# A change to a kernel

A Trainium2 kernel in raw Bass. Each change is traced through the code before it is run; then its result is given, and at the end why.

## The inputs

From the reference program:

~~~python
kernel_name = 'mk_seq_postln_d1_jaxref_r8_07f90b'
~~~

The reference program's inputs, by name, type and shape:

~~~text
L0_attn_x: float32 [16, 256, 128]
L0_attn_Wq: float32 [128, 128]
L0_attn_Wk: float32 [128, 128]
L0_attn_Wv: float32 [128, 128]
L0_attn_Wo: float32 [128, 128]
L0_attn_W_gamma: float32 [2, 64]
L0_attn_b_gamma: float32 [2, 64]
L0_attn_W_lambda: float32 [2, 64]
L0_attn_b_lambda: float32 [2, 64]
L0_ffn_w_gate: float32 [352, 128]
L0_ffn_w_up: float32 [352, 128]
L0_ffn_w_down: float32 [128, 352]
~~~

## The kernel

This version passes the check below. Parts that the changes do not touch are left out, as marked.

~~~python
from contextlib import ExitStack
import concourse.bass as bass
from concourse import mybir
ALU = mybir.AluOpType
ACT = mybir.ActivationFunctionType
AX = mybir.AxisListType
F32 = mybir.dt.float32
I32 = mybir.dt.int32
P = 128
BATCH, T, D = 16, 256, 128
H, DK = 2, 64
FF = 352
BLK = 16
TILES = BATCH * T // P
GT = 4
GW = GT * P
GROUPS = TILES // GT
SEQ = GW // T
PT = 2
PAIRS = TILES // PT
CH = [(0, P), (P, P), (2 * P, FF - 2 * P)]
FB = FF // BLK
DB = D // BLK
HW = PT * FF
NW = HW + PT * D
HB = HW // BLK
NB = NW // BLK
LN_EPS = 1e-5
NORM_MAX = 1e12
LOG_GAIN = 2.0 ** 20
LOG_FLOOR = 2.0 ** -62
EXP_BITS = 0x7F800000
ROUND_GAIN = 1.5 * 2.0 ** 22
SIXTH = (1.0 + 2.0 ** -22) / 6.0
SCALE_MIN = 1e-12
MID = P // 2 - 1
MARKS = 2 * GT
SPAN_MAX = 64.0
def postln_block(nc, xT_d, x_d, wqkv_d, wo_d, gates_d, wg_d, wu_d, wd_d, const_d, out_d):
    ctx = ExitStack()
    with ctx:
        def sb(name, shape, dt=F32):
            return ctx.enter_context(nc.sbuf_tensor(name, shape, dt))
        def sem(name):
            return ctx.enter_context(nc.semaphore(name))
        wqkv = sb("wqkv", [P, 3, P])
        wo = sb("wo", [P, P])
        gates = sb("gates", [P, 4])
        neg_gates = sb("neg_gates", [P, 4])
        consts = sb("consts", [P, 3, P])
        ident, head_ones, causal = consts[:, 0, :], consts[:, 1, :], consts[:, 2, :]
        ones = sb("ones", [P, T])
        log_floor = sb("log_floor", [P, 1])
        norm_bias = sb("norm_bias", [P, 1])
        zero = sb("zero", [P, 1])
        half = sb("half", [P, GT])
        eps = sb("eps", [P, GT])
        w_raw = sb("w_raw", [P, 9, P])
        w_q = sb("w_q", [P, 9, P])
        w_t = sb("w_t", [P, 9, P])
        w_c = sb("w_c", [P, 9, P])
        w_scale = sb("w_scale", [P, 9 * DB])
        w_inv = sb("w_inv", [P, 9 * DB])
        w_pad = sb("w_pad", [P, 9 * DB])
        wgT = sb("wgT", [P, FF])
        wuT = sb("wuT", [P, FF])
        wdT = sb("wdT", [P, 3, P])
        xT = sb("xT", [P, GROUPS, GW])
        x = sb("x", [P, TILES, P])
        x1 = x
        q_sb = sb("q_sb", [P, 2, GW])
        v_sb = sb("v_sb", [P, 2, GW])
        k_sq = sb("k_sq", [P, GW])
        ss_log = sb("ss_log", [P, GW])
        k_rn = sb("k_rn", [P, GW])
        kn = sb("kn", [P, 2, GW])
        e_lam = sb("e_lam", [P, GW])
        e_gam = sb("e_gam", [P, GW])
        one_plus = sb("one_plus", [P, GW])
        inv_rho = sb("inv_rho", [P, GW])
        log_inv = sb("log_inv", [P, GW])
        rho = sb("rho", [P, GW])
        cum = sb("cum", [P, GW])
        cent = sb("cent", [P, GW])
        gap = sb("gap", [P, SEQ])
        marks = sb("marks", [P, GROUPS * MARKS])
        spans = sb("spans", [P, GROUPS * MARKS])
        reach = sb("reach", [P, 3])
        reach_gain = sb("reach_gain", [P, 3])
        abs_gates = sb("abs_gates", [P, 4])
        gate_reach = sb("gate_reach", [P, 2])
        far = sb("far", [P, 1])
        y_sum = sb("y_sum", [P, GW])
        row_sel = sb("row_sel", [P, P])
        fold = sb("fold", [P, DK])
        too_far = sb("too_far", [1, 1], I32)
        anchor = sb("anchor", [P, SEQ])
        grow = sb("grow", [P, GW])
        fall = sb("fall", [P, 2, GW])
        wr = sb("wr", [P, GW])
        u_sb = sb("u_sb", [P, 2, SEQ, 3, P])
        uT = sb("uT", [P, 2, SEQ, 3, P])
        a_sb = sb("a_sb", [P, 2, 2 * SEQ, 3, P])
        yT = sb("yT", [P, 2, GW])
        res = sb("res", [P, 2, GT, P])
        stats = sb("stats", [P, GT, 6])
        mv = sb("mv", [P, 2, GT, 2])
        var_eps = sb("var_eps", [P, 2, GT])
        rstd = sb("rstd", [P, 2, GT])
        shifted = sb("shifted", [P, 2, GT, P])
        block_max = sb("block_max", [P, NB])
        block_scale = sb("block_scale", [P, 2, NB])
        block_inv = sb("block_inv", [P, NB])
        b_norm = sb("b_norm", [P, 2, NW])
        b_magic = sb("b_magic", [P, 2, NW])
        b_sum = sb("b_sum", [P, 2, NW])
        b_exp = b_sum
        b_round = sb("b_round", [P, 2, NW])
        b_q = sb("b_q", [P, 2, NW])
        xqT = sb("xqT", [P, 2, PT, P])
        silu = sb("silu", [P, 2, PT, FF])
        hidden = sb("hidden", [P, PT * FF])
        hqT = sb("hqT", [P, 2, 3, PT, P])
        res2 = sb("res2", [P, 2, PT, P])
        stats2 = sb("stats2", [P, PT, 6])
        mv2 = sb("mv2", [P, 2, PT, 2])
        var_eps2 = sb("var_eps2", [P, 2, PT])
        rstd2 = sb("rstd2", [P, 2, PT])
        shift2 = sb("shift2", [P, 2, PT])
        y_out = sb("y_out", [P, 2, PT, P])
        ps = ctx.enter_context(nc.psum_tensor("ps", [P, 8, 512], F32))
        ps_k, ps_q, ps_v = ps[:, 0, :], ps[:, 1, :], ps[:, 2, :]
        ps_ss = ps_q
        ps_u = [ps[:, 3, 0:3 * P], ps[:, 4, 0:3 * P]]
        ps_y = ps[:, 3, :]
        ps_o = ps[:, 4, :]
        ps_a = [ps[:, b, 0:3 * P] for b in (5, 6, 7, 2)]
        ps_g, ps_up = ps[:, 0:2, 0:FF], ps[:, 2:4, 0:FF]
        ps_ht = ps[:, 4:6, :]
        ps_xt = ps[:, 6, 0:PT * P]
        ps_dn = ps[:, 7, 0:PT * P]
        names = """loaded_w loaded_c loaded_x0 loaded_x1 loaded_xr loaded_xtok loaded_ffn pads setup
            k_proj q_proj v_proj k_summed scored u_turned y_summed o_proj
            q_copied k_squared ss_logged k_rnormed lam_exp gam_exp inv_logged rho_done fall_done grow_done
            anchored crossed u_copied
            k_normed plus_one inv_done cum_done centred gapped written u_grown u_moved v_copied masked y_done
            res_done stat_done agg_done eps_added rstd_done shifted x1_done
            w_amax w_sc w_pd w_iv w_nrm w_ex w_cc w_sum w_rnd w_qd w_turned w_copied
            x_turned x_copied gate_up siluted hidden amaxed scaled padded inverted
            normed exp_cut magic summed rounded quantised h_turned h_copied down
            res2_done stat2_done agg2_done eps2_added rstd2_done shift2_done normed2
            stored_a stored_b
            marked spanned reached gate_reached judged counted far_known
# ... lines 154 to 156 left out
        S = {n: sem(n) for n in names}
        first_run = {}
        def after(eng, name, count):
            if isinstance(count, int) and count <= 0:
                return
            eng.wait_ge(S[name], count + first_run.get(name, 0))
        def cols(buf, p):
            return buf[:, p, :]
        def blocks(ap):
            return ap.rearrange("p (b k) -> p b k", k=BLK)
        def over_blocks(scales):
            n = scales.shape[-1]
            return scales.unsqueeze(2).to_broadcast([P, n, BLK])
        def attention_steps(eng, step):
            for j in range(4):
                step(j, j % 2, j // 2)
            with eng.Fori(2, GROUPS // 2) as i:
                step(2 * i, 0, i)
                step(2 * i + 1, 1, i)
            for j in range(GROUPS, GROUPS + 2):
                step(j, j % 2, j // 2)
        def live(j, lag):
            return not isinstance(j, int) or lag <= j < GROUPS + lag
        def ffn_steps(eng, step):
            for j in range(8):
                step(j, j % 2, j // 2)
            with eng.Fori(4, PAIRS // 2) as i:
                step(2 * i, 0, i)
                step(2 * i + 1, 1, i)
            for j in range(PAIRS, PAIRS + 6):
                step(j, j % 2, j // 2)
        def live2(j, lag):
            return not isinstance(j, int) or lag <= j < PAIRS + lag
        def batch(j):
            return (0 if live2(j, 2) else HW), (NW if live2(j, 0) else HW)
        def second_run(eng, step):
            first_run.update({"x_turned": PAIRS, "x_copied": PAIRS, "gate_up": 2 * PAIRS, "siluted": PAIRS,
                              "hidden": PAIRS, "amaxed": 2 * PAIRS, "scaled": PAIRS + 2, "padded": PAIRS + 2,
                              "inverted": PAIRS + 2, "normed": 2 * PAIRS, "exp_cut": PAIRS + 2,
                              "magic": PAIRS + 2, "summed": PAIRS + 2, "rounded": PAIRS + 2,
                              "quantised": PAIRS + 2, "h_turned": PAIRS, "h_copied": 2 * PAIRS, "down": PAIRS,
                              "res2_done": PAIRS, "stat2_done": PAIRS, "agg2_done": PAIRS, "eps2_added": PAIRS,
                              "rstd2_done": PAIRS, "shift2_done": PAIRS, "normed2": PAIRS,
                              "stored_a": 8 * PAIRS, "stored_b": 8 * PAIRS})
            ffn_steps(eng, step)
            first_run.clear()
        def if_too_far(eng):
            eng.wait_ge(S["far_known"], 1)
            return eng.If(eng.value_load(too_far[0:1, 0:1]) > 0)
        def rounding(j):
            return not isinstance(j, int) or 0 <= j < PAIRS + 2
# ... lines 208 to 224 left out
            def step(j, p, i):
                if not live2(j, 6):
                    return
                g = j - 6
                after(sp, "normed2", g + 1)
                dst = out_d[bass.ts(g, PT * P), :].rearrange("(t p) d -> p t d", p=P)
                sp.dma_start(dst, y_out[:, p]).then_inc(S[("stored_a", "stored_b")[p]], 16)
# ... lines 232 to 240 left out
        def _(pe):
            pe.wait_ge(S["loaded_w"], 48)
            pe.wait_ge(S["loaded_c"], 16)
            def scores(g, p, s):
                after(pe, "v_copied", g + 1)
                after(pe, "q_copied", g + 1)
                for hd in range(H):
                    n, rows = H * s + hd, slice(DK * hd, DK * hd + DK)
                    after(pe, "crossed", 4 * (g - 1) + n + 1)
                    pe.matmul(ps_a[n][:, 0:2 * P], v_sb[rows, p, s * T:s * T + P],
                              q_sb[rows, p, s * T:(s + 1) * T], start=True, stop=True)
                for hd in range(H):
                    n, rows = H * s + hd, slice(DK * hd, DK * hd + DK)
                    pe.matmul(ps_a[n][:, 2 * P:3 * P], v_sb[rows, p, s * T + P:(s + 1) * T],
                              q_sb[rows, p, s * T + P:(s + 1) * T], start=True, stop=True).then_inc(S["scored"], 1)
            def step(j, p, i):
                o = p ^ 1
# ... lines 258 to 363 left out
            with if_too_far(pe):
                pe.wait_ge(S["slow_x"], 16)
                with pe.Fori(0, GROUPS) as g:
# ... lines 367 to 369 left out
                    pe.matmul(ps[:, 1, :], wqkv[:, 0, :], rhs, start=True, stop=True)
                    pe.matmul(ps[:, 2, :], wqkv[:, 2, :], rhs, start=True, stop=True).then_inc(S["slow_proj"], 1)
                    pe.wait_ge(S["slow_sq"], g + 1)
                    pe.matmul(ps[:, 3, :], head_ones, k_sq[:, :], start=True, stop=True).then_inc(S["slow_ss"], 1)
                    with pe.Fori(0, DK) as n:
                        pe.wait_ge(S["slow_sel"], g * DK + n + 1)
                        pe.wait_ge(S["slow_prod"], g * DK + n + 1)
                        pe.matmul(ps[:, 4, :], row_sel[:, :], v_sb[:, 0, :], start=True, stop=True)
                        pe.matmul(ps[:, 5, :], row_sel[:, :], q_sb[:, 0, :], start=True, stop=True).then_inc(S["slow_rows"], 1)
                    pe.wait_ge(S["slow_y"], g + 1)
                    for t in range(GT):
                        mm = pe.matmul(ps[:, 6, t * P:(t + 1) * P], yT[:, 0, t * P:(t + 1) * P], wo[:, :],
                                       start=True, stop=True, skip_group_check=True)
                    mm.then_inc(S["slow_out"], 1)
                pe.wait_ge(S["slow_x1"], GROUPS + 1)
                second_run(pe, step2)
        @block.scalar
        def _(act):
            nc.scalar.preload_act_table_set("natural_log_exp_and_others")
            act.wait_ge(S["loaded_w"], 48)
            act.wait_ge(S["setup"], 1)
            def cross(g, p, units):
                for n in units:
                    after(act, "masked", 4 * g + n + 1)
                    nc.scalar.copy(a_sb[:, p, n, 1, :], ps_a[n][:, P:2 * P]).then_inc(S["crossed"], 1)
            def step(j, p, i):
                o = p ^ 1
                if live(j, 1):
                    g = j - 1
                    after(act, "q_proj", g + 1)
                    after(act, "scored", 4 * (g - 1))
                    nc.scalar.copy(cols(q_sb, o), ps_q).then_inc(S["q_copied"], 1)
                    after(act, "k_normed", g + 1)
                    after(act, "plus_one", g)
                    nc.scalar.activation(e_lam[:, :], cols(kn, o), ACT.Exp, scale=gates[:, 0:1],
                                         bias=gates[:, 1:2]).then_inc(S["lam_exp"], 1)
                    after(act, "inv_done", g)
                    nc.scalar.activation(e_gam[:, :], cols(kn, o), ACT.Exp, scale=neg_gates[:, 2:3],
                                         bias=neg_gates[:, 3:4]).then_inc(S["gam_exp"], 1)
                    after(act, "inv_done", g + 1)
                    after(act, "cum_done", 2 * g)
                    nc.scalar.activation(log_inv[:, :], inv_rho[:, :], ACT.Ln, bias=zero[:, 0:1]).then_inc(S["inv_logged"], 1)
                    after(act, "inv_logged", g + 1)
                    after(act, "written", g)
                    nc.scalar.activation(rho[:, :], log_inv[:, :], ACT.Exp, scale=-1.0,
                                         bias=zero[:, 0:1]).then_inc(S["rho_done"], 1)
                    after(act, "y_summed", g - 1)
                    cross(g, o, (0, 1))
                if live(j, 0):
                    after(act, "k_proj", j + 1)
                    after(act, "k_summed", j)
                    nc.scalar.activation(k_sq[:, :], ps_k, ACT.Square).then_inc(S["k_squared"], 1)
                if live(j, 1):
                    after(act, "centred", g + 1)
                    after(act, "u_grown", g)
                    nc.scalar.activation(grow[:, :], cent[:, :], ACT.Exp, bias=zero[:, 0:1]).then_inc(S["grow_done"], 1)
                    after(act, "gapped", g + 1)
                    after(act, "u_moved", g)
                    nc.scalar.activation(anchor[:, :], gap[:, :], ACT.Exp, bias=zero[:, 0:1]).then_inc(S["anchored"], 1)
                    after(act, "y_done", g - 1)
                    nc.scalar.activation(cols(fall, o), cent[:, :], ACT.Exp, scale=-1.0,
                                         bias=zero[:, 0:1]).then_inc(S["fall_done"], 1)
                    cross(g, o, (2, 3))
                if live(j, 0):
                    g = j
                    after(act, "k_summed", g + 1)
                    nc.scalar.activation(ss_log[:, :], ps_ss, ACT.Ln, scale=LOG_GAIN,
                                         bias=log_floor[:, 0:1]).then_inc(S["ss_logged"], 1)
                    after(act, "ss_logged", g + 1)
                    after(act, "k_normed", g)
                    nc.scalar.activation(k_rn[:, :], ss_log[:, :], ACT.Exp, scale=-0.5,
                                         bias=norm_bias[:, 0:1]).then_inc(S["k_rnormed"], 1)
                if live(j, 1):
                    g = j - 1
                    after(act, "y_summed", g - 1)
                    for s in range(SEQ):
                        after(act, "u_turned", 2 * g + s + 1)
                        nc.scalar.copy(uT[:, o, s].rearrange("p b t -> p (b t)"), ps_u[s]).then_inc(S["u_copied"], 1)
            attention_steps(act, step)
            act.wait_ge(S["w_turned"], 1)
            nc.scalar.copy(wgT[:, :], ps[:, 4, 0:FF]).then_inc(S["w_copied"], 1)
            nc.scalar.copy(wuT[:, :], ps[:, 5, 0:FF]).then_inc(S["w_copied"], 1)
            def step2(j, p, i):
                o = p ^ 1
                if live2(j, 2):
                    g = j - 2
                    after(act, "x_turned", g + 1)
                    after(act, "gate_up", 2 * (g - 1))
                    nc.scalar.copy(xqT[:, p].rearrange("p t k -> p (t k)"), ps_xt).then_inc(S["x_copied"], 1)
                if live2(j, 4):
                    g = j - 4
                    after(act, "h_turned", g + 1)
                    after(act, "down", g - 1)
                    nc.scalar.copy(hqT[:, p, 0:2].rearrange("p c t k -> p (c t k)"), ps_ht[:, 0, :]).then_inc(S["h_copied"], 1)
                    rows = CH[2][1]
                    nc.scalar.copy(hqT[0:rows, p, 2].rearrange("p t k -> p (t k)"),
                                   ps_ht[0:rows, 1, 0:PT * P]).then_inc(S["h_copied"], 1)
                if live2(j, 2):
                    g = j - 2
                    after(act, "gate_up", 2 * g + 1)
                    after(act, "hidden", g - 1)
                    nc.scalar.activation(silu[:, p], ps_g, ACT.Silu).then_inc(S["siluted"], 1)
                if live2(j, 6):
                    g = j - 6
                    after(act, "shift2_done", g + 1)
                    after(act, ("stored_a", "stored_b")[p], 16 * (i - 3))
                    for t in range(PT):
                        last = nc.scalar.activation(y_out[:, p, t, :], res2[:, p, t, :], ACT.Identity,
                                                    scale=rstd2[:, p, t:t + 1], bias=shift2[:, p, t:t + 1])
                    last.then_inc(S["normed2"], 1)
            ffn_steps(act, step2)
            with if_too_far(act):
                nc.scalar.preload_act_table_set("natural_log_exp_and_others")
                with act.Fori(0, GROUPS) as g:
                    act.wait_ge(S["slow_proj"], g + 1)
                    nc.scalar.activation(k_sq[:, :], ps[:, 0, :], ACT.Square).then_inc(S["slow_sq"], 1)
                    nc.scalar.copy(q_sb[:, 0, :], ps[:, 1, :])
                    act.wait_ge(S["slow_ss"], g + 1)
                    nc.scalar.activation(ss_log[:, :], ps[:, 3, :], ACT.Ln, scale=LOG_GAIN,
                                         bias=log_floor[:, 0:1]).then_inc(S["slow_log"], 1)
                    act.wait_ge(S["slow_log"], g + 1)
                    nc.scalar.activation(k_rn[:, :], ss_log[:, :], ACT.Exp, scale=-0.5,
                                         bias=norm_bias[:, 0:1]).then_inc(S["slow_rn"], 1)
                    act.wait_ge(S["slow_kn"], g + 1)
                    nc.scalar.activation(e_lam[:, :], kn[:, 0, :], ACT.Exp, scale=gates[:, 0:1], bias=gates[:, 1:2])
                    nc.scalar.activation(e_gam[:, :], kn[:, 0, :], ACT.Exp, scale=neg_gates[:, 2:3],
                                         bias=neg_gates[:, 3:4]).then_inc(S["slow_exp"], 1)
                act.wait_ge(S["slow_x1"], GROUPS + 1)
                second_run(act, step2)
        @block.vector
        def _(dve):
            v = nc.vector
            v.memset(w_raw[64:P, 2, :], 0.0)
            v.memset(w_raw[64:P, 5, :], 0.0)
            v.memset(w_raw[:, 8, FF - 2 * P:P], 0.0).then_inc(S["pads"], 1)
            v.memset(ones[:, :], 1.0)
            v.memset(log_floor[:, :], LOG_FLOOR)
            v.memset(norm_bias[:, :], 10.0 * 0.6931471805599453)
            v.memset(zero[:, :], 0.0)
            v.memset(half[:, :], -0.5)
            v.memset(eps[:, :], LN_EPS)
            v.memset(reach_gain[:, 0:1], 1.0)
            v.memset(reach_gain[:, 1:2], 0.8)
            v.memset(reach_gain[:, 2:3], SPAN_MAX / 10.0)
            dve.wait_ge(S["loaded_w"], 48)
            v.tensor_scalar(neg_gates[:, :], gates[:, :], -1.0, None, ALU.mult).then_inc(S["setup"], 1)
            dve.wait_ge(S["setup"], 1)
            dve.wait_ge(S["loaded_c"], 16)
            def quantise_weights():
                dve.wait_ge(S["loaded_ffn"], 80)
                raw = w_raw[:, :, :].rearrange("p c k -> p (c k)")
                qn = w_q[:, :, :].rearrange("p c k -> p (c k)")
                tt = w_t[:, :, :].rearrange("p c k -> p (c k)")
                cc = w_c[:, :, :].rearrange("p c k -> p (c k)")
                v.tensor_reduce(w_pad[:, :], blocks(raw), AX.X, ALU.max, apply_absolute_value=True).then_inc(S["w_amax"], 1)
                dve.wait_ge(S["w_amax"], 1)
                v.tensor_scalar(w_scale[:, :], w_pad[:, :], 1.0 / 6.0, SCALE_MIN, ALU.mult, ALU.max).then_inc(S["w_sc"], 1)
                v.tensor_scalar(w_pad[:, :], w_pad[:, :], SIXTH, SCALE_MIN, ALU.mult, ALU.max).then_inc(S["w_pd"], 1)
                dve.wait_ge(S["w_pd"], 1)
                v.reciprocal(w_inv[:, :], w_pad[:, :]).then_inc(S["w_iv"], 1)
                dve.wait_ge(S["w_iv"], 1)
                v.tensor_tensor(blocks(raw), blocks(raw), over_blocks(w_inv[:, :]), ALU.mult).then_inc(S["w_nrm"], 1)
                dve.wait_ge(S["w_nrm"], 1)
                v.tensor_scalar(tt.bitcast(I32), raw.bitcast(I32), EXP_BITS, None, ALU.bitwise_and).then_inc(S["w_ex"], 1)
                dve.wait_ge(S["w_ex"], 1)
                v.tensor_scalar(cc, tt, ROUND_GAIN, ROUND_GAIN, ALU.mult, ALU.max).then_inc(S["w_cc"], 1)
                dve.wait_ge(S["w_cc"], 1)
                v.tensor_tensor(tt, cc, raw, ALU.add).then_inc(S["w_sum"], 1)
                dve.wait_ge(S["w_sum"], 1)
                v.tensor_tensor(raw, tt, cc, ALU.subtract).then_inc(S["w_rnd"], 1)
                dve.wait_ge(S["w_rnd"], 1)
                dve.wait_ge(S["w_sc"], 1)
                v.tensor_tensor(blocks(qn), blocks(raw), over_blocks(w_scale[:, :]), ALU.mult).then_inc(S["w_qd"], 1)
            def judge_reach():
                dve.wait_ge(S["marked"], GROUPS)
                m3 = marks[:, :].rearrange("p (s h) -> p s h", h=4)
                s3 = spans[:, :].rearrange("p (s h) -> p s h", h=4)
                v.tensor_copy(s3[:, :, 0], m3[:, :, 0])
                v.tensor_tensor(s3[:, :, 1:4], m3[:, :, 1:4], m3[:, :, 0:3], ALU.subtract).then_inc(S["spanned"], 1)
                dve.wait_ge(S["spanned"], 1)
                v.tensor_tensor(m3[:, :, 0], s3[:, :, 1], s3[:, :, 2], ALU.add).then_inc(S["spanned"], 1)
                v.tensor_reduce(reach[:, 0:1], spans[:, :], AX.X, ALU.max).then_inc(S["reached"], 1)
                dve.wait_ge(S["spanned"], 2)
                v.tensor_reduce(reach[:, 1:2], m3[:, :, 0], AX.X, ALU.max).then_inc(S["reached"], 1)
                v.tensor_tensor(abs_gates[:, :], gates[:, :], neg_gates[:, :], ALU.max).then_inc(S["gate_reached"], 1)
                dve.wait_ge(S["gate_reached"], 1)
                v.tensor_tensor(gate_reach[:, 0:1], abs_gates[:, 0:1], gates[:, 1:2], ALU.add)
                v.tensor_tensor(gate_reach[:, 1:2], abs_gates[:, 2:3], gates[:, 3:4], ALU.subtract).then_inc(S["gate_reached"], 1)
                dve.wait_ge(S["gate_reached"], 2)
                v.tensor_reduce(reach[:, 2:3], gate_reach[:, :], AX.X, ALU.max).then_inc(S["reached"], 1)
                dve.wait_ge(S["reached"], 3)
                v.tensor_tensor(reach[:, :], reach[:, :], reach_gain[:, :], ALU.mult).then_inc(S["reached"], 1)
                dve.wait_ge(S["reached"], 4)
                v.tensor_reduce(far[:, :], reach[:, :], AX.X, ALU.max).then_inc(S["reached"], 1)
                dve.wait_ge(S["reached"], 5)
                v.tensor_scalar(far[:, :], far[:, :], SPAN_MAX, None, ALU.is_gt).then_inc(S["judged"], 1)
            def mask(g, p, units):
                for n in units:
                    after(dve, "scored", 4 * g + n + 1)
                    pair = ps_a[n].rearrange("p (b t) -> p b t", b=3)[:, 0:3:2, :]
                    v.tensor_tensor(a_sb[:, p, n, 0:3:2, :], pair, causal.unsqueeze(1).to_broadcast([P, 2, P]),
                                    ALU.mult).then_inc(S["masked"], 1)
            def step(j, p, i):
                o = p ^ 1
                if live(j, 1):
                    g = j - 1
                    after(dve, "k_rnormed", g + 1)
                    after(dve, "gam_exp", g - 1)
                    after(dve, "lam_exp", g - 1)
                    v.scalar_tensor_tensor(out=cols(kn, o), in0=k_rn[:, :], scalar=NORM_MAX, in1=ps_k,
                                           op0=ALU.min, op1=ALU.mult).then_inc(S["k_normed"], 1)
                    after(dve, "v_proj", g + 1)
                    after(dve, "scored", 4 * (g - 1))
                    v.tensor_copy(cols(v_sb, o), ps_v).then_inc(S["v_copied"], 1)
                    after(dve, "lam_exp", g + 1)
                    v.tensor_scalar(one_plus[:, :], e_lam[:, :], 1.0, None, ALU.add).then_inc(S["plus_one"], 1)
                    after(dve, "plus_one", g + 1)
                    after(dve, "gam_exp", g + 1)
                    after(dve, "inv_logged", g)
                    v.scalar_tensor_tensor(out=inv_rho[:, :], in0=e_gam[:, :], scalar=1.0, in1=one_plus[:, :],
                                           op0=ALU.add, op1=ALU.mult).then_inc(S["inv_done"], 1)
                if live(j, 2):
                    g = j - 2
                    after(dve, "y_summed", g + 1)
                    after(dve, "fall_done", g + 1)
                    after(dve, "o_proj", g - 1)
                    v.scalar_tensor_tensor(out=cols(yT, p), in0=ps_y, scalar=-1.0, in1=cols(fall, p),
                                           op0=ALU.mult, op1=ALU.mult).then_inc(S["y_done"], 1)
                if live(j, 1):
                    g = j - 1
                    after(dve, "inv_logged", g + 1)
                    for s in range(SEQ):
# ... lines 602 to 632 left out
                    after(dve, "res_done", g + 1)
                    for t in range(GT):
                        st = v.bn_stats(stats[:, t, :], res[:, p, t, :])
                    st.then_inc(S["stat_done"], 1)
                    after(dve, "stat_done", g + 1)
                    after(dve, "shifted", g - 1)
                if live(j, 1):
                    mask(j - 1, o, (3,))
                if live(j, 2):
                    for t in range(GT):
                        st = v.bn_aggr(mv[:, p, t, :], stats[:, t, :])
                    st.then_inc(S["agg_done"], 1)
                if isinstance(j, int) and j == 0:
                    quantise_weights()
            attention_steps(dve, step)
            dve.wait_ge(S["w_turned"], 1)
            v.tensor_copy(wdT[:, 0:2, :].rearrange("p c n -> p (c n)"), ps[:, 6, 0:2 * P])
            v.tensor_copy(wdT[0:CH[2][1], 2, :], ps[0:CH[2][1], 6, 2 * P:3 * P]).then_inc(S["w_copied"], 1)
            dve.wait_ge(S["x1_done"], GROUPS)
            def step2(j, p, i):
                o = p ^ 1
                if live2(j, 5):
                    g = j - 5
                    after(dve, "down", g + 1)
                    after(dve, "normed2", g - 1)
                    v.tensor_tensor(res2[:, o].rearrange("p t d -> p (t d)"),
                                    x1[:, bass.ts(g, PT), :].rearrange("p t d -> p (t d)"), ps_dn,
                                    ALU.add).then_inc(S["res2_done"], 1)
                if live2(j, 2):
                    g = j - 2
                    after(dve, "siluted", g + 1)
                    after(dve, "gate_up", 2 * (g + 1))
                    v.tensor_tensor(hidden[:, :].rearrange("p (t f) -> p t f", t=PT), silu[:, p], ps_up,
                                    ALU.mult).then_inc(S["hidden"], 1)
                if live2(j, 5):
                    g = j - 5
                    after(dve, "res2_done", g + 1)
                    for t in range(PT):
                        st = v.bn_stats(stats2[:, t, :], res2[:, o, t, :])
                    st.then_inc(S["stat2_done"], 1)
                if rounding(j - 1):
                    b = j - 1
                    lo, hi = batch(b)
                    if live2(j, 5):
                        after(dve, "stat2_done", j - 4)
                        after(dve, "shift2_done", j - 6)
                    after(dve, "summed", b + 1)
                    after(dve, "quantised", b - 1)
                    v.tensor_tensor(b_round[:, o, lo:hi], b_sum[:, o, lo:hi], b_magic[:, o, lo:hi],
                                    ALU.subtract).then_inc(S["rounded"], 1)
                if live2(j, 5):
                    g = j - 5
                    if isinstance(j, int) and not rounding(j - 1):
                        after(dve, "stat2_done", g + 1)
                        after(dve, "shift2_done", g - 1)
                    for t in range(PT):
                        st = v.bn_aggr(mv2[:, o, t, :], stats2[:, t, :])
                    st.then_inc(S["agg2_done"], 1)
                if isinstance(j, int) and j == PAIRS and not first_run:
                    judge_reach()
                if isinstance(j, int) and j == PAIRS + 3 and not first_run:
                    dve.wait_ge(S["counted"], 1)
                    v.tensor_scalar(too_far[:, :], ps_xt[0:1, 0:1], 0.5, None, ALU.is_gt).then_inc(S["far_known"], 1)
                if rounding(j):
                    b = j
                    lo, hi = batch(b)
                    bl, bh = lo // BLK, hi // BLK
                    n_max = 0
                    if live2(j, 0):
                        src = x1[:, bass.ts(b, PT), :].rearrange("p t d -> p (t d)")
                    if live2(j, 0):
                        v.tensor_reduce(block_max[:, HB:NB], blocks(src), AX.X, ALU.max,
                                        apply_absolute_value=True).then_inc(S["amaxed"], 1)
                    if live2(j, 2):
                        after(dve, "hidden", b - 1)
                        v.tensor_reduce(block_max[:, 0:HB], blocks(hidden[:, :]), AX.X, ALU.max,
                                        apply_absolute_value=True).then_inc(S["amaxed"], 1)
                    done = b + 1 if isinstance(b, int) and b < 2 else 2 * b
                    if isinstance(b, int) and b >= PAIRS:
                        done = 2 * PAIRS - 2 + (b - PAIRS + 1)
                    after(dve, "amaxed", done)
                    after(dve, "quantised", b - 1)
                    v.tensor_scalar(block_scale[:, p, bl:bh], block_max[:, bl:bh], 1.0 / 6.0, SCALE_MIN,
                                    ALU.mult, ALU.max).then_inc(S["scaled"], 1)
                    v.tensor_scalar(block_max[:, bl:bh], block_max[:, bl:bh], SIXTH, SCALE_MIN,
                                    ALU.mult, ALU.max).then_inc(S["padded"], 1)
                    after(dve, "padded", b + 1)
                    v.reciprocal(block_inv[:, bl:bh], block_max[:, bl:bh]).then_inc(S["inverted"], 1)
                    after(dve, "inverted", b + 1)
                    after(dve, "summed", b - 1)
                    if live2(j, 2):
                        v.tensor_tensor(blocks(b_norm[:, p, 0:HW]), blocks(hidden[:, :]),
                                        over_blocks(block_inv[:, 0:HB]), ALU.mult).then_inc(S["normed"], 1)
                    if live2(j, 0):
                        v.tensor_tensor(blocks(b_norm[:, p, HW:NW]), blocks(src),
                                        over_blocks(block_inv[:, HB:NB]), ALU.mult).then_inc(S["normed"], 1)
                    after(dve, "normed", done)
                    v.tensor_scalar(b_exp[:, p, lo:hi].bitcast(I32), b_norm[:, p, lo:hi].bitcast(I32), EXP_BITS, None,
                                    ALU.bitwise_and).then_inc(S["exp_cut"], 1)
                    after(dve, "exp_cut", b + 1)
                    v.tensor_scalar(b_magic[:, p, lo:hi], b_exp[:, p, lo:hi], ROUND_GAIN, ROUND_GAIN,
                                    ALU.mult, ALU.max).then_inc(S["magic"], 1)
                if live2(j, 5):
                    g = j - 5
                    after(dve, "rstd2_done", g + 1)
                    after(dve, "normed2", g - 1)
                    v.scalar_tensor_tensor(out=shift2[:, o, :], in0=mv2[:, o, :, 0], scalar=-1.0, in1=rstd2[:, o, :],
                                           op0=ALU.mult, op1=ALU.mult).then_inc(S["shift2_done"], 1)
            ffn_steps(dve, step2)
            with if_too_far(dve):
                v.memset(one_plus[:, :], 0.0).then_inc(S["slow_prod"], 1)
                with dve.Fori(0, GROUPS) as g:
                    dve.wait_ge(S["slow_rn"], g + 1)
                    v.scalar_tensor_tensor(out=kn[:, 0, :], in0=k_rn[:, :], scalar=NORM_MAX, in1=ps[:, 0, :],
                                           op0=ALU.min, op1=ALU.mult).then_inc(S["slow_kn"], 1)
                    v.tensor_copy(v_sb[:, 0, :], ps[:, 2, :])
                    dve.wait_ge(S["slow_exp"], g + 1)
                    v.tensor_scalar(one_plus[:, :], e_lam[:, :], 1.0, None, ALU.add).then_inc(S["slow_plus"], 1)
                    dve.wait_ge(S["slow_plus"], g + 1)
                    v.scalar_tensor_tensor(out=inv_rho[:, :], in0=e_gam[:, :], scalar=1.0, in1=one_plus[:, :],
                                           op0=ALU.add, op1=ALU.mult).then_inc(S["slow_inv"], 1)
                    dve.wait_ge(S["slow_inv"], g + 1)
                    v.reciprocal(rho[:, :], inv_rho[:, :]).then_inc(S["slow_rho"], 1)
                    dve.wait_ge(S["slow_rho"], g + 1)
                    v.scalar_tensor_tensor(out=wr[:, :], in0=rho[:, :], scalar=-1.0, in1=kn[:, 0, :],
                                           op0=ALU.add, op1=ALU.mult).then_inc(S["slow_wr"], 1)
                    dve.wait_ge(S["slow_wr"], g + 1)
                    v.memset(y_sum[:, :], 0.0).then_inc(S["slow_sum"], 1)
                    with dve.Fori(0, DK) as n:
                        dve.wait_ge(S["slow_rows"], g * DK + n + 1)
                        v.tensor_tensor(inv_rho[:, :], wr[:, :], ps[:, 4, :], ALU.mult).then_inc(S["slow_in"], 1)
                        dve.wait_ge(S["slow_in"], g * DK + n + 1)
                        for s in range(SEQ):
                            seq = slice(s * T, (s + 1) * T)
                            sc = v.tensor_tensor_scan(cum[:, seq], rho[:, seq], inv_rho[:, seq], 0.0, ALU.mult, ALU.add)
                        sc.then_inc(S["slow_state"], 1)
                        dve.wait_ge(S["slow_state"], g * DK + n + 1)
                        v.tensor_tensor(cent[:, :], cum[:, :], ps[:, 5, :], ALU.mult).then_inc(S["slow_prod"], 1)
                        dve.wait_ge(S["slow_prod"], g * DK + n + 2)
                        dve.wait_ge(S["slow_sum"], g * (DK + 1) + n + 1)
                        v.tensor_tensor(y_sum[:, :], y_sum[:, :], cent[:, :], ALU.add).then_inc(S["slow_sum"], 1)
                    dve.wait_ge(S["slow_sum"], (g + 1) * (DK + 1))
                    v.tensor_scalar(yT[:, 0, :], y_sum[:, :], -1.0, None, ALU.mult).then_inc(S["slow_y"], 1)
                    dve.wait_ge(S["slow_out"], g + 1)
                    v.tensor_tensor(res[:, 0].rearrange("p t d -> p (t d)"),
                                    x[:, bass.ts(g, GT), :].rearrange("p t d -> p (t d)"), ps[:, 6, :],
                                    ALU.add).then_inc(S["slow_res"], 1)
                    dve.wait_ge(S["slow_res"], g + 1)
                    for t in range(GT):
                        st = v.bn_stats(stats[:, t, :], res[:, 0, t, :])
                    st.then_inc(S["slow_stat"], 1)
                    dve.wait_ge(S["slow_stat"], g + 1)
                    v.memset(far[:, :], 0.0)
                    for t in range(GT):
                        st = v.bn_aggr(mv[:, 0, t, :], stats[:, t, :])
                    st.then_inc(S["slow_agg"], 1)
                    dve.wait_ge(S["slow_x1"], g + 2)
                dve.wait_ge(S["slow_x1"], GROUPS + 1)
                second_run(dve, step2)
        @block.gpsimd
        def _(pool):
            gp = nc.gpsimd
            pool.wait_ge(S["setup"], 1)
            def step(j, p, i):
                o = p ^ 1
                if live(j, 1):
                    g = j - 1
                    after(pool, "grow_done", g + 1)
                    after(pool, "written", g + 1)
                    after(pool, "u_turned", 2 * (g - 1))
                    for s in range(SEQ):
                        seq = slice(s * T, (s + 1) * T)
                        last = gp.tensor_tensor(u_sb[:, o, s, 0:3:2, :], wr[:, seq].rearrange("p (b t) -> p b t", b=2),
                                                grow[:, seq].rearrange("p (b t) -> p b t", b=2), ALU.mult)
                    last.then_inc(S["u_grown"], 1)
                    after(pool, "u_grown", g + 1)
                    after(pool, "anchored", g + 1)
                    gp.tensor_tensor(u_sb[:, o, :, 1, :], u_sb[:, o, :, 0, :],
                                     anchor[:, :].unsqueeze(2).to_broadcast([P, SEQ, P]), ALU.mult).then_inc(S["u_moved"], 1)
                if live(j, 2):
                    g = j - 2
                    after(pool, "agg_done", g + 1)
                    gp.tensor_tensor(var_eps[:, p, :], mv[:, p, :, 1], eps[:, :], ALU.add).then_inc(S["eps_added"], 1)
                    gp.tensor_tensor(shifted[:, p], res[:, p], mv[:, p, :, 0:1].to_broadcast([P, GT, P]),
                                     ALU.subtract).then_inc(S["shifted"], 1)
                    after(pool, "eps_added", g + 1)
                    gp.tensor_tensor(rstd[:, p, :], var_eps[:, p, :], half[:, :], ALU.pow).then_inc(S["rstd_done"], 1)
                    after(pool, "shifted", g + 1)
                    after(pool, "rstd_done", g + 1)
                    at = pool.snap(GT * g) if not isinstance(g, int) else GT * g
                    gp.tensor_tensor(x1[:, bass.ds(at, GT), :], shifted[:, p],
                                     rstd[:, p, :].unsqueeze(2).to_broadcast([P, GT, P]), ALU.mult).then_inc(S["x1_done"], 1)
            attention_steps(pool, step)
            def step2(j, p, i):
                o = p ^ 1
                if rounding(j - 1):
                    b = j - 1
                    lo, hi = batch(b)
                    after(pool, "rounded", b + 1)
                    after(pool, "scaled", b + 1)
                    after(pool, "x_turned", b - 1 if not isinstance(b, int) else min(b - 1, PAIRS))
                    after(pool, "h_turned", b - 3)
                    gp.tensor_tensor(blocks(b_q[:, o, lo:hi]), blocks(b_round[:, o, lo:hi]),
                                     over_blocks(block_scale[:, o, lo // BLK:hi // BLK]), ALU.mult).then_inc(S["quantised"], 1)
                if live2(j, 5):
                    g = j - 5
                    after(pool, "agg2_done", g + 1)
                    gp.tensor_tensor(var_eps2[:, o, :], mv2[:, o, :, 1], eps[:, 0:PT], ALU.add).then_inc(S["eps2_added"], 1)
                    after(pool, "eps2_added", g + 1)
                    after(pool, "normed2", g - 1)
                    gp.tensor_tensor(rstd2[:, o, :], var_eps2[:, o, :], half[:, 0:PT], ALU.pow).then_inc(S["rstd2_done"], 1)
                if rounding(j):
                    b = j
                    lo, hi = batch(b)
                    after(pool, "magic", b + 1)
                    gp.tensor_tensor(b_sum[:, p, lo:hi], b_magic[:, p, lo:hi], b_norm[:, p, lo:hi],
                                     ALU.add).then_inc(S["summed"], 1)
            ffn_steps(pool, step2)
            with if_too_far(pool):
                gp.tensor_tensor(fold[:, :], ident[:, 0:DK], ident[:, DK:P], ALU.add).then_inc(S["slow_zero"], 1)
                pool.wait_ge(S["slow_zero"], 1)
                gp.memset(var_eps[:, 0, :], 0.0).then_inc(S["slow_x1"], 1)
                with pool.Fori(0, GROUPS) as g:
                    with pool.Fori(0, DK) as n:
                        pool.wait_ge(S["slow_prod"], g * DK + n + 1)
                        at = pool.snap(n)
                        gp.tensor_tensor(row_sel[:, :], head_ones, fold[:, bass.ds(at, 1)].to_broadcast([P, P]),
                                         ALU.mult).then_inc(S["slow_sel"], 1)
                    pool.wait_ge(S["slow_agg"], g + 1)
                    gp.tensor_tensor(var_eps[:, 0, :], mv[:, 0, :, 1], eps[:, :], ALU.add).then_inc(S["slow_eps"], 1)
                    gp.tensor_tensor(shifted[:, 0], res[:, 0], mv[:, 0, :, 0:1].to_broadcast([P, GT, P]),
# ... lines 864 to 873 left out
def kernel(**inputs):
# ... lines 875 to 877 left out
    def arr(name):
        return np.asarray(inputs[name])
# ... lines 880 to 900 left out
    args = [nc.dram_tensor(n, a.shape, mybir.dt.from_np(a.dtype), kind="ExternalInput").ap() for n, a in arrays.items()]
    args.append(nc.dram_tensor("out", (BATCH * T, D), F32, kind="ExternalOutput").ap())
# ... lines 903 to 906 left out
~~~

## The check

Each version is built for the chip and then run in the instruction-level simulator with its race detector on. The run must end, and the outputs must be finite and agree with the reference within bounds. A version can fail by a data race, a semaphore race, a deadlock, NaN or inf, wrong values, a read of memory that it has not written, or a refusal by the build. The simulator fills memory that was never written with NaN and refuses most reads of bytes that still belong to an earlier tile.

## Change 1, to the kernel above

~~~diff
--- before.py
+++ after.py
@@ -35,7 +35,7 @@
 SCALE_MIN = 1e-12
 MID = P // 2 - 1
 MARKS = 2 * GT
-SPAN_MAX = 64.0
+SPAN_MAX = 1.0
 def postln_block(nc, xT_d, x_d, wqkv_d, wo_d, gates_d, wg_d, wu_d, wd_d, const_d, out_d):
     ctx = ExitStack()
     with ctx:
~~~

### Trace

1. The diff has one hunk: `SPAN_MAX = 64.0` becomes `1.0`. It feeds `v.memset(reach_gain[:, 2:3], SPAN_MAX / 10.0)` (6.4 becomes 0.1) and `v.tensor_scalar(far, far, SPAN_MAX, None, ALU.is_gt)`. No shape, buffer size, bank or semaphore count changes. It does touch the value that decides `too_far`, and so the branch `eng.If(... > 0)` on every engine.

2. What does the new test compare? `reach[:, 0:1]` is the largest entry of `spans`, with gain 1.0. `reach[:, 1:2]` is a sum of two spans with gain 0.8. The gate term was 6.4·r > 64, and is now 0.1·r > 1. Both mean r > 10, so that term is unchanged. The other two thresholds fall by a factor of 64.

3. Is a span above 1 in these inputs? `MARKS = 2 * GT` gives 8 marks per group of two sequences, so four per sequence of 256, or about 64 tokens per span. Each token adds ln((1+e_gam)(1+e_lam)), which is positive. A mean above 1/64 = 0.016 is enough to pass 1. With ordinary gates the exponentials are large enough for that, so some partition among 128 passes. The marking lines are left out and the gate data is not printed, so this is very likely rather than certain. The next steps follow the branch when taken.

4. Are counts in the repeated feed-forward run right? `second_run` offsets `amaxed` by 2·16 and `scaled` by 18, matching one first run of `PAIRS + 2` batches. `stored_a` gets 8·16 = 128, the eight stores of one parity at 16 each. These agree.

5. Slow group g=0, first part. PE projects into banks 0, 1 and 2 and raises `slow_proj` to 1. ACT squares, raises `slow_sq` to 1, then issues `nc.scalar.copy(q_sb[:, 0, :], ps[:, 1, :])` after that increment. PE waits `slow_sq` 1 and issues the bank 3 matmul with `slow_ss`. DVE waits `slow_rn` 1, which follows ACT's wait on `slow_ss`, and only then issues the kn operation and `v.tensor_copy(v_sb[:, 0, :], ps[:, 2, :])`.

6. What holds PE's n=0 reads of those buffers? PE waits `slow_sel` ≥ 1 and `slow_prod` ≥ 1, then runs `pe.matmul(ps[:, 4, :], row_sel[:, :], v_sb[:, 0, :]...)` and the same with `q_sb`. The first `slow_prod` increment comes from `v.memset(one_plus[:, :], 0.0)`, before the DVE loop. Pool's first `slow_sel` waits only `slow_prod` ≥ 1 and its own `fold`. Neither follows the `v_sb` copy or the `q_sb` copy.

7. Could another wait close it? `slow_sq` is raised before the q copy. `slow_ss` is PE's own increment and lies upstream of the v copy. `slow_log`, `slow_wr` and `slow_sum` are never awaited by PE in the printed loop. Lines 367 to 369 are left out, but they stand before the projections, whose increment the two copies need; they cannot order PE after copies of this group. The suspicion stands: PE reads `v_sb` while DVE has yet to write it.

8. A later group, g=1, n=0: PE needs `slow_prod` ≥ 65. The memset's 1 plus 64 products of group 0 already make 65. Pool's `slow_sel` 65 needs that and passing `slow_agg` 1, from group 0. Again nothing follows group 1's copies. The last group, g=7, needs 449 = 1 + 7·64, already reached.

9. Within a group, n=1: `slow_prod` 2 comes from DVE's product after `slow_rows` 1, later on the same queue than the v copy. Bank 4 and 5 rewrites are held by that product, and Pool's rewrite of `row_sel` likewise. The DVE's `slow_prod` wait of n+2 counts the memset. These close, so the loop does not deadlock and the hole is only n=0.

10. Does hardware order help? The Trainium skill's overview says that engines run in parallel and synchronise only through semaphores, so PE's short path after the bank 3 matmul is not held by ACT's Ln and Exp or DVE's copy. On the usual timing PE reads the old fast-path `v_sb`, which is finite.

11. Weighing: if the branch is taken, the first fault met is the unordered pair PE read of `v_sb`/`q_sb` against the DVE and ACT writes, on every schedule. Wrong values would follow from stale rows, but later. A pass needs all spans at or below 1, which is unlikely. The forecast is a data race in the slow path.

Verdict before the run: it fails with a data race (chance of passing: 14 in 100).

### Result

The version failed with a data race.

~~~text
RaceCondition: Single-core race (core 0)
READ(q_sb) without proper synchronization with prior op WRITE(q_sb) which is Activation instruction #236, but this READ is only synchronized with Activation instructions through #235.
Prior Instruction I-1695 : ACT TensorCopy out=[dt.float32@q_sb_set:[[1024, 128], [1, 512]]] in=[dt.float32@ps_set+512:[[4096, 128], [1, 512]]] 
Current Instruction I-890 :  PE Matmult out=[dt.float32@ps_set+2560:[[4096, 128], [1, 512]]] in=[dt.float32@q_sb_set:[[1024, 128], [1, 512]], dt.float32@row_sel_set:[[128, 128], [1, 128]]] start_tensor_calc=True stop_tensor_calc=True tile_size=(128, 128) tile_position=(0, 0)  update:S[slow_rows]++1
~~~

## Trying a fix

Step 6 found it: PE's `q_sb` read (I-890) updating `slow_rows` is covered through Activation #235, not ACT's copy #236 (I-1695). PE needs a wait behind both that copy and DVE's `v_sb` copy; `slow_wr` follows both, whereas `slow_exp` misses the latter.

~~~diff
--- before.py
+++ after.py
@@ -372,4 +372,5 @@
                     pe.wait_ge(S["slow_sq"], g + 1)
                     pe.matmul(ps[:, 3, :], head_ones, k_sq[:, :], start=True, stop=True).then_inc(S["slow_ss"], 1)
+                    pe.wait_ge(S["slow_wr"], g + 1)
                     with pe.Fori(0, DK) as n:
                         pe.wait_ge(S["slow_sel"], g * DK + n + 1)
~~~

DVE raises `slow_wr` after its `v_sb` copy and its wait on `slow_exp`, which ACT raises after the `q_sb` copy, so both writes precede PE's loop. PE has already raised `slow_ss`, so no cycle arises, and the next `slow_wr` needs PE's next `slow_proj`, so the count is safe. The risk is a second fault in the slow path or the repeated feed-forward run, partly left out and never reached before. Chance of passing: 76 in 100.

The patched version passed the check.

The pass confirms that `slow_wr` closes the hole for both copies on the path the failing run took; the patched version was not run on a chip. It cures the fault and keeps `SPAN_MAX = 1.0`. PE's first row matmuls give up any overlap with `inv_rho`, `rho` and `wr`; `slow_plus` would hold less. The forecast's "never reached before" is too wide: the failing run had already entered the slow path. That the version with 64.0 never entered it is an inference, since no printed run shows the branch with 64.0.

## Why change 1 failed

A compute instruction's increment covers that instruction and the compute instructions before it on the same engine, together with what that engine had already waited for. The message counts instructions this way, and the Trainium skill's PSUM page calls the ScalarE and VectorE queues strict FIFO. An increment raised ahead of a copy therefore says nothing of that copy.

A chip would be exposed to the same fault, since engines order only through semaphores and PE could read stale rows (not run).

With 64.0 these lines were most likely protected only by the branch not being taken, since that version passed with the same hole in its code.

The trace in hindsight. The forecast was right, and steps 5 to 7 decided it. The counts hold: 65 = 1 + 64, 449 = 1 + 7·64, and 128 = 8·16. The failing run settles that the branch is taken, which step 3 could only call very likely, since the marking code and gate data are not printed. Step 7 reasoned correctly around left-out lines. It closed on `v_sb`, while the message names the `q_sb` half of the same hole; the `v_sb` half was not reported, and the patched version orders both. Step 10's stale read of `v_sb` is not confirmed by the message. Step 9's finding that the loop does not deadlock agrees with the patched version's pass.

To carry over. When a changed threshold sends a run into a branch that earlier runs likely skipped, trace each buffer of that branch from its write to its first read. Check that the increment awaited sits on or after the write, since one raised by an earlier instruction of the same engine does not cover it.
